# A change to a kernel

A Trainium2 kernel in Tile. Each change is traced through the code before it is run; then its result is given, and at the end why.

## The reference

~~~python
import numpy as np
import jax
import jax.numpy as jnp
def _softmax(x, axis=-1):
    return jax.nn.softmax(x, axis=axis)
def _gelu(x):
    return jax.nn.gelu(x, approximate=True)
def _silu(x):
    return jax.nn.silu(x)
def _sigmoid(x):
    return jax.nn.sigmoid(x)
def _layernorm(x, axis=-1, eps=1e-5):
    m = jnp.mean(x, axis=axis, keepdims=True)
    v = jnp.var(x, axis=axis, keepdims=True)
    return (x - m) / jnp.sqrt(v + eps)
def _scatter_add(tgt, idx, src, axis=0):
    return tgt.at[idx].add(src)
def _segment_sum(src, seg, n):
    return jax.ops.segment_sum(src, seg, n)
kernel_name = 'mk_conv_seq_d2_conv_nchw128_ded18b'
def setup_inputs(seed: int = 0):
    np.random.seed(seed)
    _w = jnp.asarray
    def _rec_inputs():
        import jax
        import jax.numpy as jnp
        _gk = jax.random.key(seed)
        x = -0.0005207 + 1.001 * jax.random.normal(jax.random.fold_in(_gk, 1), (16, 128, 32, 32), jnp.float32)
        return x
    x = _rec_inputs()
    def _L0_conv_setup():
        import jax, jax.numpy as jnp
        import numpy as np
        NUM_HEADS = 4
        IN_CHANNELS = 128
        key = jax.random.key(seed)
        k_x, k_wq, k_bq, k_wo, k_bo = jax.random.split(key, 5)
        b, c, h, w = (16, IN_CHANNELS, 32, 32)
        x = jax.random.normal(k_x, (b, c, h, w), dtype=jnp.float32)
        w_qkv = jax.random.normal(k_wq, (c * 3 * NUM_HEADS, c), dtype=jnp.float32) * 0.02
        b_qkv = jax.random.normal(k_bq, (c * 3 * NUM_HEADS,), dtype=jnp.float32) * 0.02
        w_out = jax.random.normal(k_wo, (c, c * NUM_HEADS), dtype=jnp.float32) * 0.02
        b_out = jax.random.normal(k_bo, (c,), dtype=jnp.float32) * 0.02
        return {'x': x, 'w_qkv': w_qkv, 'b_qkv': b_qkv, 'w_out': w_out, 'b_out': b_out}
    _L0_conv_all = _L0_conv_setup()
    _L0_conv_in = {k: v for k, v in _L0_conv_all.items() if k in ('w_qkv', 'b_qkv', 'w_out', 'b_out', )}
    del _L0_conv_all
    def _L1_conv_setup():
        import jax, jax.numpy as jnp
        import numpy as np
        ABITS = 4
        WBITS = 4
        BN_EPS = 1e-05
        def _ste(x, q):
            return x + jax.lax.stop_gradient(q - x)
        def act_quant(x):
            levels = (1 << ABITS) - 1
            xc = jnp.clip(x, 0.0, 1.0)
            q = jnp.round(xc * levels) / levels
            return _ste(xc, q)
        def weight_quant(w):
            n = (1 << WBITS - 1) - 1
            alpha = jnp.max(jnp.abs(w)) + 1e-12
            wc = jnp.clip(w / alpha, -1.0, 1.0)
            q = jnp.round(wc * n) / n * alpha
            return _ste(w, q)
        def conv3x3(x, w):
            return jax.lax.conv_general_dilated(x, w, window_strides=(1, 1), padding=((1, 1), (1, 1)), dimension_numbers=('NCHW', 'OIHW', 'NCHW'))
        def batchnorm(x, gamma, beta):
            mean = jnp.mean(x, axis=(0, 2, 3), keepdims=True)
            var = jnp.var(x, axis=(0, 2, 3), keepdims=True)
            xhat = (x - mean) * jax.lax.rsqrt(var + BN_EPS)
            return xhat * gamma[None, :, None, None] + beta[None, :, None, None]
        key = jax.random.key(seed)
        k = jax.random.split(key, 3)
        C = 128
        x = jax.random.normal(k[0], (64, C, 56, 56), dtype=jnp.float32)
        w1 = jax.random.normal(k[1], (C, C, 3, 3), dtype=jnp.float32) * 0.05
        w2 = jax.random.normal(k[2], (C, C, 3, 3), dtype=jnp.float32) * 0.05
        return {'x': x, 'w1': w1, 'w2': w2, 'gamma1': jnp.ones((C,), jnp.float32), 'beta1': jnp.zeros((C,), jnp.float32), 'gamma2': jnp.ones((C,), jnp.float32), 'beta2': jnp.zeros((C,), jnp.float32)}
    _L1_conv_all = _L1_conv_setup()
    _L1_conv_in = {k: v for k, v in _L1_conv_all.items() if k in ('w1', 'w2', 'gamma1', 'beta1', 'gamma2', 'beta2', )}
    del _L1_conv_all
    return {
        "x": x,
        "L0_conv_w_qkv": _L0_conv_in["w_qkv"],
        "L0_conv_b_qkv": _L0_conv_in["b_qkv"],
        "L0_conv_w_out": _L0_conv_in["w_out"],
        "L0_conv_b_out": _L0_conv_in["b_out"],
        "L1_conv_w1": _L1_conv_in["w1"],
        "L1_conv_w2": _L1_conv_in["w2"],
        "L1_conv_gamma1": _L1_conv_in["gamma1"],
        "L1_conv_beta1": _L1_conv_in["beta1"],
        "L1_conv_gamma2": _L1_conv_in["gamma2"],
        "L1_conv_beta2": _L1_conv_in["beta2"],
    }
def reference(x, L0_conv_w_qkv, L0_conv_b_qkv, L0_conv_w_out, L0_conv_b_out, L1_conv_w1, L1_conv_w2, L1_conv_gamma1, L1_conv_beta1, L1_conv_gamma2, L1_conv_beta2):
    import jax
    import jax.numpy as jnp
    def _L0_conv_ref(x, w_qkv, b_qkv, w_out, b_out):
        import jax, jax.numpy as jnp
        import numpy as np
        NUM_HEADS = 4
        IN_CHANNELS = 128
        b, c, h, w = x.shape
        nh = NUM_HEADS
        qkv = jnp.einsum('bchw,oc->bohw', x, w_qkv) + b_qkv[None, :, None, None]
        qkv = qkv.reshape(b, nh, 3 * c, h, w)
        q, k, v = (qkv[:, :, :c], qkv[:, :, c:2 * c], qkv[:, :, 2 * c:])
        q = q.transpose(0, 1, 3, 4, 2).reshape(b * nh, h * w, c)
        k = k.reshape(b * nh, c, h * w)
        v = v.transpose(0, 1, 3, 4, 2).reshape(b * nh, h * w, c)
        scores = jnp.einsum('bnc,bcm->bnm', q, k) * c ** (-0.5)
        attn = jax.nn.softmax(scores, axis=-1)
        out = jnp.einsum('bnm,bmc->bnc', attn, v)
        out = out.reshape(b, nh, h, w, c).transpose(0, 4, 1, 2, 3).reshape(b, nh * c, h, w)
        out = jnp.einsum('bchw,oc->bohw', out, w_out) + b_out[None, :, None, None]
        return out + x
    def _L1_conv_ref(x, w1, w2, gamma1, beta1, gamma2, beta2):
        import jax, jax.numpy as jnp
        import numpy as np
        ABITS = 4
        WBITS = 4
        BN_EPS = 1e-05
        def _ste(x, q):
            return x + jax.lax.stop_gradient(q - x)
        def act_quant(x):
            levels = (1 << ABITS) - 1
            xc = jnp.clip(x, 0.0, 1.0)
            q = jnp.round(xc * levels) / levels
            return _ste(xc, q)
        def weight_quant(w):
            n = (1 << WBITS - 1) - 1
            alpha = jnp.max(jnp.abs(w)) + 1e-12
            wc = jnp.clip(w / alpha, -1.0, 1.0)
            q = jnp.round(wc * n) / n * alpha
            return _ste(w, q)
        def conv3x3(x, w):
            return jax.lax.conv_general_dilated(x, w, window_strides=(1, 1), padding=((1, 1), (1, 1)), dimension_numbers=('NCHW', 'OIHW', 'NCHW'))
        def batchnorm(x, gamma, beta):
            mean = jnp.mean(x, axis=(0, 2, 3), keepdims=True)
            var = jnp.var(x, axis=(0, 2, 3), keepdims=True)
            xhat = (x - mean) * jax.lax.rsqrt(var + BN_EPS)
            return xhat * gamma[None, :, None, None] + beta[None, :, None, None]
        identity = x
        out = act_quant(x)
        out = conv3x3(out, weight_quant(w1))
        out = batchnorm(out, gamma1, beta1)
        out = act_quant(out)
        out = conv3x3(out, weight_quant(w2))
        out = batchnorm(out, gamma2, beta2)
        return out + identity
    def _gn(v, G=32, eps=1e-5):
        B_, C_, H_, W_ = v.shape
        g = v.reshape(B_, G, C_ // G, H_, W_)
        m = jnp.mean(g, axis=(2, 3, 4), keepdims=True)
        s = jnp.var(g, axis=(2, 3, 4), keepdims=True)
        return ((g - m) / jnp.sqrt(s + eps)).reshape(v.shape)
    def _ln_c(v, eps=1e-6):
        m = jnp.mean(v, axis=1, keepdims=True)
        s = jnp.var(v, axis=1, keepdims=True)
        return (v - m) / jnp.sqrt(s + eps)
    def _ln_t(v, eps=1e-5):
        m = jnp.mean(v, axis=-1, keepdims=True)
        s = jnp.var(v, axis=-1, keepdims=True)
        return (v - m) / jnp.sqrt(s + eps)
    def _to_tokens(v):
        B_, C_, H_, W_ = v.shape
        return v.reshape(B_, C_, H_ * W_).transpose(0, 2, 1)
    def _from_tokens(t, like):
        B_, C_, H_, W_ = like.shape
        return t.transpose(0, 2, 1).reshape(B_, C_, H_, W_)
    x = _L0_conv_ref(x, L0_conv_w_qkv, L0_conv_b_qkv, L0_conv_w_out, L0_conv_b_out)
    x = _L1_conv_ref(x, L1_conv_w1, L1_conv_w2, L1_conv_gamma1, L1_conv_beta1, L1_conv_gamma2, L1_conv_beta2)
    return x
~~~

## The kernel

This version passes the check below.

~~~python
from contextlib import ExitStack
import concourse.bass as bass
import concourse.tile as tile
from concourse import bass_isa, mybir
from concourse.bass import ts
from concourse.masks import make_identity
from concourse._compat import with_exitstack
F32 = mybir.dt.float32
BF16 = mybir.dt.bfloat16
AF = mybir.ActivationFunctionType
ALU = mybir.AluOpType
AX = mybir.AxisListType
PSUM = bass.MemoryType.PSUM
NH = 4
A_LEVELS = 15.0
W_LEVELS = 7.0
BN_EPS = 1e-5
ALPHA_EPS = 1e-12
MAGIC = 12582912.0
@with_exitstack
def attention_then_quantized_convs(
    ctx: ExitStack,
    tc: tile.TileContext,
    x: bass.AP,
    wqkv: bass.AP,
    bqkv: bass.AP,
    woT: bass.AP,
    bo: bass.AP,
    cw1: bass.AP,
    cw2: bass.AP,
    bnp: bass.AP,
    out: bass.AP,
):
    nc = tc.nc
    B, C, N = x.shape
    P = 128
    assert C == P
    HALF = 512
    NHF = N // HALF
    NCH = N // P
    NPR = NCH // 2
    QCH = HALF // P
    VW = 132
    W = 32
    H = N // W
    NTAP = 9
    RPH = HALF // W
    qscale = float(C) ** -0.5
    const = ctx.enter_context(tc.tile_pool(name="const", bufs=1))
    xres = ctx.enter_context(tc.tile_pool(name="xres", bufs=1))
    A_sb = const.tile([P, NH, P], F32, name="A_sb")
    M_sb = const.tile([P, NH, P], F32, name="M_sb")
    u_sb = const.tile([P, NH], F32, name="u_sb")
    bo2 = const.tile([P, 1], F32, name="bo2")
    bnp_sb = const.tile([P, 4], F32, name="bnp_sb")
    wq = [const.tile([P, NTAP, P], BF16, name=f"wq{n}") for n in range(2)]
    s2 = [const.tile([P, 1], F32, name=f"s2_{n}") for n in range(2)]
    sg = [const.tile([P, 1], F32, name=f"sg{n}") for n in range(2)]
    be = [const.tile([P, 1], F32, name=f"be{n}") for n in range(2)]
    vaug = [const.tile([P, NCH, VW], F32, name=f"vaug{i}") for i in range(2)]
    for t in vaug:
        nc.gpsimd.memset(t[:, :, P : P + 1], 1.0)
    ident = const.tile([P, P], F32, name="ident")
    make_identity(nc, ident)
    NPAD = 6
    pads = []
    for i in range(NPAD):
        t = const.tile([P, H + 2, W + 2], BF16, name=f"pad{i}")
        nc.gpsimd.memset(t, 0.0)
        pads.append(t)
    NEARLY = 3
    ys = [const.tile([P, N], F32, name=f"y{b}") for b in range(NEARLY)]
    stats = [
        const.tile([P, B * NHF, nc.vector.BN_STATS_DIM], F32, name=f"stats{n}") for n in range(2)
    ]
    xt = [xres.tile([P, N], F32, name=f"x{b}") for b in range(B)]
    def quantize(pool, pad, src, scale, bias, r0=0, rows=H):
        t = pool.tile([P, rows * W], F32, tag="qt", name="qt")
        nc.scalar.activation(t, src[:, r0 * W : (r0 + rows) * W], AF.Relu, bias=bias, scale=scale)
        nc.vector.tensor_scalar(t, t, A_LEVELS, MAGIC, ALU.min, ALU.add)
        nc.vector.tensor_scalar(
            pad[:, 1 + r0 : 1 + r0 + rows, 1 : W + 1],
            t.rearrange("p (h w) -> p h w", w=W),
            MAGIC,
            None,
            ALU.subtract,
        )
    def conv(pool, tag, b, n, pad, y):
        for hf in range(NHF):
            ps = pool.tile([P, RPH, W], F32, tag=tag, name=f"psc{n}_{b}_{hf}")
            for tap in range(NTAP):
                dy, dx = divmod(tap, 3)
                r0 = hf * RPH + dy
                nc.tensor.matmul(
                    ps,
                    lhsT=wq[n][:, tap, :],
                    rhs=pad[:, r0 : r0 + RPH, dx : dx + W],
                    start=(tap == 0),
                    stop=(tap == NTAP - 1),
                )
            flat = ps.rearrange("p h w -> p (h w)")
            nc.vector.bn_stats(stats[n][:, b * NHF + hf, :], flat)
            nc.scalar.copy(y[:, ts(hf, HALF)], flat)
    with ExitStack() as ph:
        pool = lambda name, bufs, **kw: ph.enter_context(tc.tile_pool(name=name, bufs=bufs, **kw))
        sp = pool("s", 3)
        qp = pool("q", 4)
        mp = pool("m", 2)
        accp = pool("acc", 3)
        smp = pool("small", 4)
        tp1 = pool("tmp1", 1)
        wp = pool("wprep", 1)
        ps_s = pool("ps_s", 2, space=PSUM)
        ps_o = pool("ps_o", 2, space=PSUM)
        ps_m = pool("ps_m", 2, space=PSUM)
        wqkv_sb = wp.tile([P, NH, 3, P], F32, name="wqkv_sb")
        wo_sb = wp.tile([P, NH, P], F32, name="wo_sb")
        bqkv_sb = wp.tile([P, NH, 3], F32, name="bqkv_sb")
        bo_sb = wp.tile([P, 1], F32, name="bo_sb")
        raws = [wp.tile([P, NTAP * P], F32, name="raw") for _ in range(2)]
        nc.sync.dma_start(out=wqkv_sb[:, 0, 0:2, :], in_=wqkv[:, 0, 0:2, :])
        nc.scalar.dma_start(out=bqkv_sb, in_=bqkv)
        nc.sync.dma_start(out=xt[0], in_=x[0])
        nc.scalar.dma_start(out=wqkv_sb[:, 0, 2, :], in_=wqkv[:, 0, 2, :])
        nc.scalar.dma_start(out=wo_sb, in_=woT)
        nc.scalar.dma_start(out=wqkv_sb[:, 1:NH], in_=wqkv[:, 1:NH])
        nc.scalar.dma_start(out=bo_sb, in_=bo)
        nc.scalar.dma_start(out=bnp_sb, in_=bnp)
        for b in range(1, B):
            nc.sync.dma_start(out=xt[b], in_=x[b])
            if b < 3:
                cw = (cw1, cw2)[b - 1]
                nc.sync.dma_start(out=raws[b - 1], in_=cw.rearrange("i t o -> i (t o)"))
        def fold_qk(h):
            ps = ps_m.tile([P, P + 1], F32, tag="mm", name=f"psA{h}")
            wk = wqkv_sb[:, h, 1, :]
            nc.tensor.matmul(ps[:, 0:P], lhsT=wqkv_sb[:, h, 0, :], rhs=wk, start=True, stop=True)
            nc.tensor.matmul(
                ps[:, P : P + 1], lhsT=wk, rhs=bqkv_sb[:, h, 0:1], start=True, stop=True
            )
            nc.vector.tensor_copy(A_sb[:, h, :], ps[:, 0:P])
            nc.vector.tensor_copy(u_sb[:, h : h + 1], ps[:, P : P + 1])
        def fold_vo(h):
            ps = ps_m.tile([P, P], F32, tag="mm", name=f"psM{h}")
            nc.tensor.matmul(
                ps, lhsT=wqkv_sb[:, h, 2, :], rhs=wo_sb[:, h, :], start=True, stop=True
            )
            nc.vector.tensor_copy(M_sb[:, h, :], ps)
        def fold_bias():
            ps = ps_m.tile([P, 1], F32, tag="mm", name="psb")
            for h in range(NH):
                nc.tensor.matmul(
                    ps,
                    lhsT=wo_sb[:, h, :],
                    rhs=bqkv_sb[:, h, 2:3],
                    start=(h == 0),
                    stop=(h == NH - 1),
                )
            nc.vector.tensor_tensor(bo2, ps, bo_sb, ALU.add)
        def conv_weights(n, mult):
            raw = raws[n]
            pmax = wp.tile([P, 1], F32, name=f"pmax{n}")
            nc.vector.tensor_reduce(pmax, raw, AX.X, ALU.max, apply_absolute_value=True)
            alpha = wp.tile([P, 1], F32, name=f"alpha{n}")
            nc.gpsimd.partition_all_reduce(alpha, pmax, P, bass_isa.ReduceOp.max)
            nc.vector.tensor_scalar(alpha, alpha, ALPHA_EPS, None, ALU.add)
            ralpha = wp.tile([P, 1], F32, name=f"ralpha{n}")
            nc.vector.reciprocal(ralpha, alpha)
            nc.vector.tensor_scalar(raw, raw, ralpha, 1.0, ALU.mult, ALU.min)
            nc.vector.tensor_scalar(raw, raw, -1.0, W_LEVELS, ALU.max, ALU.mult)
            nc.vector.tensor_scalar(raw, raw, MAGIC, None, ALU.add)
            nc.vector.tensor_scalar(
                wq[n].rearrange("p t o -> p (t o)"), raw, MAGIC, None, ALU.subtract
            )
            s = wp.tile([P, 1], F32, name=f"s{n}")
            nc.vector.tensor_scalar(s, alpha, 1.0 / (A_LEVELS * W_LEVELS), None, ALU.mult)
            nc.vector.tensor_tensor(s2[n], s, s, ALU.mult)
            nc.vector.tensor_scalar(
                sg[n], bnp_sb[:, 2 * n : 2 * n + 1], s, mult, ALU.mult, ALU.mult
            )
            nc.vector.tensor_scalar(
                be[n], bnp_sb[:, 2 * n + 1 : 2 * n + 2], mult, None, ALU.mult
            )
        units = [(b, h, f) for b in range(B) for h in range(NH) for f in range(NHF)]
        st, mall, qt, acc = {}, {}, {}, {}
        def project_q(b, h, f):
            ps = ps_m.tile([P, HALF], F32, tag="mm", name=f"psq_{b}_{h}_{f}")
            nc.tensor.matmul(
                ps, lhsT=A_sb[:, h, :], rhs=xt[b][:, ts(f, HALF)], start=True, stop=True
            )
            q = qp.tile([P, HALF], F32, tag="q", name=f"q_{b}_{h}_{f}")
            nc.vector.tensor_scalar(q, ps, u_sb[:, h : h + 1], qscale, ALU.add, ALU.mult)
            qt[b, h, f] = q
        def project_v(b, h, f):
            ps = ps_m.tile([P, QCH, P], F32, tag="mm", name=f"psv_{b}_{h}_{f}")
            for i in range(QCH):
                nc.tensor.matmul(
                    ps[:, i, :],
                    lhsT=xt[b][:, ts(QCH * f + i, P)],
                    rhs=M_sb[:, h, :],
                    start=True,
                    stop=True,
                )
            nc.scalar.copy(vaug[h % 2][:, QCH * f : QCH * (f + 1), 0:P], ps)
        run = {}
        def scores(u, j):
            b, h, f = units[u]
            if j == 0:
                st[u] = sp.tile([P, NCH, HALF], F32, tag="s", name=f"s_{u}")
            ps = ps_s.tile([P, 2, HALF], F32, tag="s", name=f"pss_{u}_{j}")
            for i in range(2):
                nc.tensor.matmul(
                    ps[:, i, :],
                    lhsT=xt[b][:, ts(2 * j + i, P)],
                    rhs=qt[b, h, f],
                    start=True,
                    stop=True,
                )
            nc.scalar.copy(st[u][:, 2 * j : 2 * j + 2, :], ps)
            if j == 1:
                run[u] = mp.tile([P, 2, HALF], F32, tag="run", name=f"run_{u}")
                nc.vector.tensor_tensor(run[u], ps, st[u][:, 0:2, :], ALU.max)
            elif j > 1:
                nc.vector.tensor_tensor(run[u], ps, run[u], ALU.max)
            if j == NPR - 1:
                r = run.pop(u)
                m1 = mp.tile([P, HALF], F32, tag="m1", name=f"m1_{u}")
                nc.vector.tensor_tensor(m1, r[:, 0, :], r[:, 1, :], ALU.max)
                mall[u] = mp.tile([P, HALF], F32, tag="mall", name=f"mall_{u}")
                nc.gpsimd.partition_all_reduce(mall[u], m1, P, bass_isa.ReduceOp.max)
        def shift(u, j):
            t = st[u][:, 2 * j : 2 * j + 2, :]
            m = mall[u].unsqueeze(1).broadcast_to([P, 2, HALF])
            nc.vector.tensor_tensor(t, t, m, ALU.subtract)
        def exponentials(u, j0, n):
            t = st[u][:, 2 * j0 : 2 * (j0 + n), :]
            nc.scalar.activation(t, t, AF.Exp)
        pso = {}
        def attend(u, i):
            b, h, f = units[u]
            if i % 2 == 0:
                pso[u] = ps_o.tile([P, 2, VW], F32, tag="o", name=f"pso_{u}_{i}")
            ps = pso[u]
            for k in range(NCH):
                nc.tensor.matmul(
                    ps[:, i % 2, 0 : P + 1],
                    lhsT=st[u][:, k, ts(i, P)],
                    rhs=vaug[h % 2][:, k, 0 : P + 1],
                    start=(k == 0),
                    stop=(k == NCH - 1),
                )
            if h == 0 and i == 0:
                acc[b, f] = accp.tile([P, QCH, P], F32, tag="acc", name=f"acc_{b}_{f}")
            if i % 2 == 1:
                rinv = smp.tile([P, 2], F32, tag="rinv", name=f"rinv_{u}_{i}")
                nc.vector.reciprocal(rinv, ps[:, :, P])
                for k in range(2):
                    a = acc[b, f][:, i - 1 + k, :]
                    if h == 0:
                        nc.vector.tensor_scalar(
                            a, ps[:, k, 0:P], rinv[:, k : k + 1], None, ALU.mult
                        )
                    else:
                        nc.vector.scalar_tensor_tensor(
                            a, ps[:, k, 0:P], rinv[:, k : k + 1], a, ALU.mult, ALU.add
                        )
        def residual(b, f):
            a = acc.pop((b, f))
            ps = ps_m.tile([P, HALF], F32, tag="mm", name=f"psr_{b}_{f}")
            for i in range(QCH):
                nc.tensor.transpose(ps[:, ts(i, P)], a[:, i, :], ident)
            dst = xt[b][:, ts(f, HALF)]
            nc.vector.scalar_tensor_tensor(dst, ps, bo2, dst, ALU.add, ALU.add)
        n = len(units)
        LAG = 2
        fold_qk(0)
        for f in range(NHF):
            project_q(0, 0, f)
        for u in range(n + LAG):
            for j in range(NPR):
                if u < n:
                    scores(u, j)
                if u == 0:
                    if j == 0:
                        fold_vo(0)
                        fold_qk(1)
                    else:
                        fold_vo(j)
                        if j + 1 < NH:
                            fold_qk(j + 1)
                        else:
                            fold_bias()
                if 0 <= u - 1 < n and j in (1, 2):
                    shift(u - 1, 2 * j - 2)
                    shift(u - 1, 2 * j - 1)
                    exponentials(u - 1, 2 * j - 2, 2)
                if u < n and j == 0 and u + NHF < n:
                    project_q(*units[u + NHF])
                if u < n and j == 2:
                    project_v(*units[u])
                if u >= LAG:
                    attend(u - LAG, j)
                    pb, ph_, pf = units[u - LAG]
                    if j == 1 and pf == 0 and ph_ == 0 and pb > 0:
                        residual(pb - 1, 1)
                    if j == 1 and pf == 1 and ph_ == NH - 1:
                        residual(pb, 0)
            if u in (8, 10):
                conv_weights(u // 2 - 4, (A_LEVELS, 1.0)[u // 2 - 4])
            if u in (18, 22, 26):
                b = (u - 18) // 4
                quantize(tp1, pads[b], xt[b], A_LEVELS, 0.0)
            if u == n:
                for b in range(NEARLY):
                    conv(ps_m, "mm", b, 0, pads[b], ys[b])
                dummy = const.tile([P, 1], F32, name="dummy")
                nc.scalar.activation(dummy, st[n - 1][:, NCH - 1, 0:1], AF.Sqrt)
            if u >= LAG:
                st.pop(u - LAG)
        residual(B - 1, 1)
    yp = ctx.enter_context(tc.tile_pool(name="y", bufs=1))
    tp = ctx.enter_context(tc.tile_pool(name="tmp", bufs=3))
    ps_c = ctx.enter_context(tc.tile_pool(name="ps_c", bufs=8, space=PSUM))
    NGR = B * NHF
    def bn_params(n):
        new = lambda what, k=1: const.tile([P, k], F32, name=f"{what}{n}")
        few, part, mv = new("few", 9), new("part", 2), new("mv", 2)
        count = float((NGR - 1) * HALF)
        nc.vector.memset(few[:, 0:1], count)
        nc.vector.bn_aggr(part, stats[n][:, 0 : NGR - 1, :].rearrange("p g s -> p (g s)"))
        nc.vector.tensor_copy(few[:, 1:2], part[:, 0:1])
        nc.vector.tensor_scalar(few[:, 2:3], part[:, 1:2], count, None, ALU.mult)
        nc.vector.tensor_copy(few[:, 3:9], stats[n][:, NGR - 1, :])
        nc.vector.bn_aggr(mv, few)
        mean, var = mv[:, 0:1], mv[:, 1:2]
        v, rt, r, t, scale, bias = (new(x) for x in ("v", "rt", "r", "t", "scale", "bias"))
        nc.vector.tensor_scalar(v, var, s2[n], BN_EPS, ALU.mult, ALU.add)
        nc.scalar.activation(rt, v, AF.Sqrt)
        nc.vector.reciprocal(r, rt)
        nc.vector.tensor_scalar(t, r, r, v, ALU.mult, ALU.mult)
        nc.vector.tensor_scalar(t, t, -0.5, 1.5, ALU.mult, ALU.add)
        nc.vector.tensor_scalar(scale, t, r, sg[n], ALU.mult, ALU.mult)
        nc.vector.tensor_scalar(t, mean, scale, None, ALU.mult)
        nc.vector.tensor_tensor(bias, be[n], t, ALU.subtract)
        return scale, bias
    RSPLIT = RPH + 1
    for b in range(NEARLY, B):
        ys.append(yp.tile([P, N], F32, name=f"y{b}"))
        quantize(tp, pads[b % NPAD], xt[b], A_LEVELS, 0.0)
        conv(ps_c, "c", b, 0, pads[b % NPAD], ys[b])
    scale1, bias1 = bn_params(0)
    for b in range(B):
        pad = pads[(B + b) % NPAD]
        if b == 0:
            quantize(tp, pad, ys[b], scale1, bias1, 0, RSPLIT)
            quantize(tp, pad, ys[b], scale1, bias1, RSPLIT, H - RSPLIT)
        else:
            quantize(tp, pad, ys[b], scale1, bias1)
        conv(ps_c, "c", b, 1, pad, ys[b])
    scale2, bias2 = bn_params(1)
    for b in range(B):
        parts = 2 if b == 0 else 1
        for i in range(parts):
            sl = ts(i, N // parts)
            t = ys[b][:, sl]
            nc.scalar.activation(t, t, AF.Identity, bias=bias2, scale=scale2)
            nc.vector.tensor_tensor(t, t, xt[b][:, sl], ALU.add)
            nc.sync.dma_start(out=out[b][:, sl], in_=t)
def kernel(
    x,
    L0_conv_w_qkv,
    L0_conv_b_qkv,
    L0_conv_w_out,
    L0_conv_b_out,
    L1_conv_w1,
    L1_conv_w2,
    L1_conv_gamma1,
    L1_conv_beta1,
    L1_conv_gamma2,
    L1_conv_beta2,
):
    import numpy as np
    import concourse.bacc as bacc
    from concourse.bass_utils import run_bass_kernel_spmd
    x = np.asarray(x)
    b, c, h, w = x.shape
    wqkv = np.asarray(L0_conv_w_qkv).reshape(NH, 3, c, c)
    bqkv = np.asarray(L0_conv_b_qkv).reshape(NH, 3, c)
    wo = np.asarray(L0_conv_w_out).reshape(c, c, NH)
    taps = lambda v: np.asarray(v).reshape(c, c, 9).transpose(1, 2, 0)
    bn = (L1_conv_gamma1, L1_conv_beta1, L1_conv_gamma2, L1_conv_beta2)
    laid = {
        "x": x.reshape(b, c, h * w),
        "wqkv": wqkv.transpose(2, 0, 1, 3),
        "bqkv": bqkv.transpose(2, 0, 1),
        "woT": wo.transpose(1, 2, 0),
        "bo": np.asarray(L0_conv_b_out).reshape(c, 1),
        "cw1": taps(L1_conv_w1),
        "cw2": taps(L1_conv_w2),
        "bnp": np.stack([np.asarray(v) for v in bn], axis=1),
    }
    nc = bacc.Bacc("TRN2", target_bir_lowering=False, num_devices=1)
    arrays, args = {}, []
    for name, a in laid.items():
        a = np.ascontiguousarray(a)
        arrays[f"in_{name}_dram"] = a
        args.append(
            nc.dram_tensor(
                f"in_{name}_dram", a.shape, mybir.dt.from_np(a.dtype), kind="ExternalInput"
            ).ap()
        )
    args.append(nc.dram_tensor("out_0_dram", (b, c, h * w), F32, kind="ExternalOutput").ap())
    with tile.TileContext(nc, schedule_with_timeline_sim=True) as tc:
        attention_then_quantized_convs(tc, *args)
    r = run_bass_kernel_spmd(nc, [arrays], core_ids=[0])
    return r.results[0]["out_0_dram"].reshape(b, c, h, w)
~~~

## The check

Each version is built for the chip and then run in the instruction-level simulator with its race detector on. The run must end, and the outputs must be finite and agree with the reference within bounds. A version can fail by a data race, a semaphore race, a deadlock, NaN or inf, wrong values, a read of memory that it has not written, or a refusal by the build. The simulator fills memory that was never written with NaN and refuses most reads of bytes that still belong to an earlier tile. Tile gives a tile its slot at its first write; tiles of one tag take their slots in the order in which the code first writes them, while other ready work may be reordered; a deadlock over slots is found when the kernel is built.

## Change 1, to the kernel above

~~~diff
--- before.py
+++ after.py
@@ -68,12 +68,15 @@
         t = const.tile([P, H + 2, W + 2], BF16, name=f"pad{i}")
         nc.gpsimd.memset(t, 0.0)
         pads.append(t)
-    NEARLY = 3
+    NEARLY = 5
     ys = [const.tile([P, N], F32, name=f"y{b}") for b in range(NEARLY)]
     stats = [
         const.tile([P, B * NHF, nc.vector.BN_STATS_DIM], F32, name=f"stats{n}") for n in range(2)
     ]
     xt = [xres.tile([P, N], F32, name=f"x{b}") for b in range(B)]
+    ps_s = ctx.enter_context(tc.tile_pool(name="ps_s", bufs=2, space=PSUM))
+    ps_o = ctx.enter_context(tc.tile_pool(name="ps_o", bufs=2, space=PSUM))
+    ps_m = ctx.enter_context(tc.tile_pool(name="ps_m", bufs=2, space=PSUM))
     def quantize(pool, pad, src, scale, bias, r0=0, rows=H):
         t = pool.tile([P, rows * W], F32, tag="qt", name="qt")
         nc.scalar.activation(t, src[:, r0 * W : (r0 + rows) * W], AF.Relu, bias=bias, scale=scale)
@@ -85,22 +88,21 @@
             None,
             ALU.subtract,
         )
-    def conv(pool, tag, b, n, pad, y):
+    def conv(b, n, pad, y):
+        ps = ps_s.tile([P, NHF, HALF], F32, tag="s", name=f"psc{n}_{b}")
         for hf in range(NHF):
-            ps = pool.tile([P, RPH, W], F32, tag=tag, name=f"psc{n}_{b}_{hf}")
             for tap in range(NTAP):
                 dy, dx = divmod(tap, 3)
                 r0 = hf * RPH + dy
                 nc.tensor.matmul(
-                    ps,
+                    ps[:, hf, :].rearrange("p (h w) -> p h w", w=W),
                     lhsT=wq[n][:, tap, :],
                     rhs=pad[:, r0 : r0 + RPH, dx : dx + W],
                     start=(tap == 0),
                     stop=(tap == NTAP - 1),
                 )
-            flat = ps.rearrange("p h w -> p (h w)")
-            nc.vector.bn_stats(stats[n][:, b * NHF + hf, :], flat)
-            nc.scalar.copy(y[:, ts(hf, HALF)], flat)
+            nc.vector.bn_stats(stats[n][:, b * NHF + hf, :], ps[:, hf, :])
+            nc.scalar.copy(y[:, ts(hf, HALF)], ps[:, hf, :])
     with ExitStack() as ph:
         pool = lambda name, bufs, **kw: ph.enter_context(tc.tile_pool(name=name, bufs=bufs, **kw))
         sp = pool("s", 3)
@@ -110,11 +112,9 @@
         smp = pool("small", 4)
         tp1 = pool("tmp1", 1)
         wp = pool("wprep", 1)
-        ps_s = pool("ps_s", 2, space=PSUM)
-        ps_o = pool("ps_o", 2, space=PSUM)
-        ps_m = pool("ps_m", 2, space=PSUM)
-        wqkv_sb = wp.tile([P, NH, 3, P], F32, name="wqkv_sb")
-        wo_sb = wp.tile([P, NH, P], F32, name="wo_sb")
+        w_sb = sp.tile([P, NCH, HALF], F32, tag="s", name="w_sb").rearrange("p k n -> p (k n)")
+        wqkv_sb = w_sb[:, 0 : NH * 3 * P].rearrange("p (h w i) -> p h w i", h=NH, w=3)
+        wo_sb = w_sb[:, NH * 3 * P : NH * 4 * P].rearrange("p (h o) -> p h o", h=NH)
         bqkv_sb = wp.tile([P, NH, 3], F32, name="bqkv_sb")
         bo_sb = wp.tile([P, 1], F32, name="bo_sb")
         raws = [wp.tile([P, NTAP * P], F32, name="raw") for _ in range(2)]
@@ -307,12 +307,12 @@
                         residual(pb, 0)
             if u in (8, 10):
                 conv_weights(u // 2 - 4, (A_LEVELS, 1.0)[u // 2 - 4])
-            if u in (18, 22, 26):
+            if u in range(18, 18 + 4 * NEARLY, 4):
                 b = (u - 18) // 4
                 quantize(tp1, pads[b], xt[b], A_LEVELS, 0.0)
             if u == n:
                 for b in range(NEARLY):
-                    conv(ps_m, "mm", b, 0, pads[b], ys[b])
+                    conv(b, 0, pads[b], ys[b])
                 dummy = const.tile([P, 1], F32, name="dummy")
                 nc.scalar.activation(dummy, st[n - 1][:, NCH - 1, 0:1], AF.Sqrt)
             if u >= LAG:
@@ -320,7 +320,6 @@
         residual(B - 1, 1)
     yp = ctx.enter_context(tc.tile_pool(name="y", bufs=1))
     tp = ctx.enter_context(tc.tile_pool(name="tmp", bufs=3))
-    ps_c = ctx.enter_context(tc.tile_pool(name="ps_c", bufs=8, space=PSUM))
     NGR = B * NHF
     def bn_params(n):
         new = lambda what, k=1: const.tile([P, k], F32, name=f"{what}{n}")
@@ -347,7 +346,7 @@
     for b in range(NEARLY, B):
         ys.append(yp.tile([P, N], F32, name=f"y{b}"))
         quantize(tp, pads[b % NPAD], xt[b], A_LEVELS, 0.0)
-        conv(ps_c, "c", b, 0, pads[b % NPAD], ys[b])
+        conv(b, 0, pads[b % NPAD], ys[b])
     scale1, bias1 = bn_params(0)
     for b in range(B):
         pad = pads[(B + b) % NPAD]
@@ -356,7 +355,7 @@
             quantize(tp, pad, ys[b], scale1, bias1, RSPLIT, H - RSPLIT)
         else:
             quantize(tp, pad, ys[b], scale1, bias1)
-        conv(ps_c, "c", b, 1, pad, ys[b])
+        conv(b, 1, pad, ys[b])
     scale2, bias2 = bn_params(1)
     for b in range(B):
         parts = 2 if b == 0 else 1
~~~

### Trace

1. The diff, hunk by hunk.
   - `NEARLY` goes from 3 to 5, so `ys` in `const` gains two [128, 1024] fp32 tiles.
   - The pools `ps_s`, `ps_o` and `ps_m` move out to the kernel's own `ctx`.
   - `conv` loses its pool and tag arguments. It takes one [P, 2, 512] PSUM tile of tag "s" per image, and each `hf` writes one half.
   - `wqkv_sb` and `wo_sb` become views of `w_sb`, a tile of tag "s" in `sp`.
   - The early quantization runs at `u in range(18, 18 + 4 * NEARLY, 4)`.
   - The calls to `conv` change, and `ps_c` is gone.

2. PSUM banks. `ps_s` has 2 slots of 2 x 512 x 4 = 4096 bytes, which is 4 banks. `ps_o` has 2 slots of 2 x 132 x 4 = 1056 bytes, padded to 2 banks. `ps_m` has 2 slots of at most 2048 bytes, which is 2 banks. The sum is 8 of 8. With `ps_c` removed, nothing asks for a ninth bank.

3. SBUF in the attention phase. `ys` adds 2 x 4096 = 8192 bytes. The removed `wprep` tiles held 4 x 3 x 128 x 4 = 6144 and 4 x 128 x 4 = 2048 bytes, also 8192. `w_sb` uses one of the three existing 16384-byte slots. The net change is exactly 0 bytes, so the total that fitted still fits. After the phase, `yp` holds 11 tiles where it held 13, and the last phase does not grow.

4. `w_sb` shapes. The flat width is 8 x 512 = 4096. Columns 0 to 1535 become h=4, w=3, i=128, and columns 1536 to 2047 become h=4, o=128. The four weight DMAs write `wqkv_sb[:, 0, 0:2, :]`, `wqkv_sb[:, 0, 2, :]`, `wo_sb` and `wqkv_sb[:, 1:NH]`, covering all 2048 columns. The folds read nothing beyond them, so no unwritten byte is read.

5. Do the slots of tag "s" in `sp` deadlock? `w_sb` takes the first slot at its DMAs, `st[0]` the second and `st[1]` the third. `st[2]` needs the slot of `w_sb`. Its last readers are `fold_vo(3)` and `fold_bias()` at u=0, j=3, all earlier in the code than `scores(2, 0)`. They need only DMAs and `ps_m` slots. `st[3]` needs `st[0]`, whose last `attend` is at u=2, j=3. A middle trip, u=60, needs the slot of `st[57]`, finished at u=59. No cycle forms.

6. The new `conv` tile. For hf=0, nine matmuls write `ps[:, 0, :]` viewed as [128, 16, 32], 512 fp32 in one bank. For hf=1 they write the next bank. Each group's `start=True` clears bits in the 2 KiB bank it writes, as the Trainium skill's PSUM page states, so the second group leaves the first alone. The rhs rows run 0 to 15 at hf=0, dy=0 and 18 to 33 at hf=1, dy=2, inside the 34 rows. `bn_stats` and the ScalarE copy read one bank from two engines, and the tracked accesses to that one tensor are serialized. Both readers accept PSUM.

7. Slots of tag "s" in `ps_s`. Scores make their last tile at u=127, j=3, and the first convs come at the end of u=128. Each conv tile is released by its own `bn_stats` and copies, which need no later conv. Images 0 and 1 take the two slots, image 2 waits for image 0, and so on up to image 15 of the second convolution. This closes.

8. Pads. Images 0 to 4 take pads 0 to 4, written from u=18 and read at u=128. Image 5 takes pad 5. Image 6 takes pad 0 after `conv(0, ...)`. In the second convolution, `pads[(16 + b) % 6]` starts at pad 4, last read by image 10, and its new write follows that read in the code. Borders stay zero. Weights `wq[0]` come from u=8, before any conv.

9. Does early `quantize` read finished images? `xt[b]` is first the DMA of `x[b]`, then `residual` adds the attention output in place. Each image has NH x NHF = 8 units. `residual(b, 0)` is issued when unit 8b+7 is attended, at u = 8b + 9. `residual(b, 1)` is issued with unit 8(b+1), at u = 8b + 10, j=1.
   - b=0: complete at u=10, quantized at u=18.
   - b=1: complete at u=18, quantized at u=22.
   - b=2: complete at u=26, j=1, quantized at the end of u=26. The last margin is already spent.
   - b=3: `residual(3, 0)` at u=33 and `residual(3, 1)` at u=34, but quantized at u=30.
   - b=4: `residual(4, 0)` at u=41 and `residual(4, 1)` at u=42, but quantized at u=34.

10. What do images 3 and 4 read? The DMA has written `xt[3]` and `xt[4]`, so the bytes are finite. The read precedes the residual write in the code, so the tracked dependency makes the residual wait for the read. That is ordered, not a race. Pads 3 and 4 therefore hold quantized raw x, without the attention output or `bo2`, and nothing rewrites them before `conv` at u=128.

11. How large is the error? With weights and biases of scale 0.02, attention is nearly uniform and adds a per-channel offset of about 0.02. The quantization step is 1/15 = 0.067, so about a quarter of in-range inputs land one level away. After batchnorm this is roughly 0.05, and it passes a second quantizer and convolution, leaving roughly 0.08 rms in images 3 and 4, with larger peaks. The shared statistics move slightly too. The bounds are not printed; a very loose aggregate bound might admit this.

12. Weighing. Space, banks, slots and conv groups close. The finding in step 9 holds on every schedule: two images enter the first convolution before their residual is added. The forecast is finite, wrong outputs, concentrated in images 3 and 4, with remaining doubt only over the tolerance.

Verdict before the run: it gives wrong values (chance of passing: 14 in 100).

### Result

The version gave wrong values.

~~~text
output 0 (16, 128, 32, 32): relative error 2.327e-02 (under 2e-2 is asked for); farthest at (3, 71, 25, 3): -1.7370593547821045 for -2.111717462539673
~~~

## Trying a fix

Step 9 found this fault. The message's farthest point, (3, 71, 25, 3), lies in image 3, quantized at u=30 before its residuals at u=33 and 34; relative error 2.327e-02 exceeds 2e-2. A repair can space the early quantizations by the eight units of an image.

~~~diff
--- before.py
+++ after.py
@@ -308,6 +308,6 @@
             if u in (8, 10):
                 conv_weights(u // 2 - 4, (A_LEVELS, 1.0)[u // 2 - 4])
-            if u in range(18, 18 + 4 * NEARLY, 4):
-                b = (u - 18) // 4
+            if u in range(18, 18 + 8 * NEARLY, 8):
+                b = (u - 18) // 8
                 quantize(tp1, pads[b], xt[b], A_LEVELS, 0.0)
             if u == n:
~~~

Images 0 to 4 are now quantized at u=18, 26, 34, 42 and 50, each eight trips after its last residual at u=10, 18, 26, 34 and 42. All five pads are written long before u=128. No tile, pool or bank changes, so the space totals stand. The remaining risk is a smaller second error behind the values, in the new conv tile or the views of w_sb, but the trace found both consistent. Chance of passing: 94 in 100.

The patched version passed the check.

The run confirms that the patched schedule brings the outputs within bounds; it was not run on a chip. The patch cures the fault and adds no order beyond what the data needs. The spacing of eight is one repair, not the only one: each image needs only to be quantized no earlier than the end of the trip of its last residual, so a stride of four that begins at u=26 (u=26, 30, 34, 38 and 42) would also come after u=10, 18, 26, 34 and 42; that variant was not run. It keeps five early images and all other hunks, and gives up only the earlier trips for images 1 to 4: image 4 moves from u=34 to u=50, still inside the attention phase. The pass covers the hunks together, so none is proven alone.

## Why change 1 failed

The rule comes from the code: program order decides which value of `xt[b]` a tracked read gets, so a read placed too early is ordered and merely premature. Before the change the stride of four met only images 0 to 2, which had margins of eight trips, four trips and, for image 2, its place at the end of the same trip. A chip following the same ordered instructions would also compute from the unfinished images, so the harm is real there; not run.

The trace in hindsight. Step 9 decided it, with step 10 adding why the values are finite and ordered. Step 2 holds: its "2 x 132 x 4 = 1056 bytes, padded to 2 banks" counts one bank for each of the two slots of `ps_o`, and the sum is 8. Step 8 holds too: (16 + 0) % 6 = 4, and the last reader of pad 4 in the first convolution is image 10. The size in step 11 was an estimate against unprinted bounds; the first result settled that doubt narrowly, and the patched version passed.

To carry over. When a constant that counts early-processed images grows, recompute for each new image the trip at which its last in-place update is issued and compare it with the trip of the early read; a stride that suited three images may overtake the producer at the fourth.
